# A change to a kernel

A Trainium2 kernel in raw Bass. Each change is traced through the code before it is run; then its result is given, and at the end why.

## The kernel

This version passes the check below. Parts that the changes do not touch are left out, as marked.

~~~python
from contextlib import ExitStack
import concourse.bass as bass
from concourse import mybir
N, D = 1250, 768
LAYERS, HEADS = 3, 4
C = D // HEADS
EDGES = 41250
SLOPE = 0.2
EPS = 1e-05
PT = 125
NT = N // PT
KP = 128
KT = D // KP
LH = LAYERS * HEADS
WD = 25
# ... lines 16 to 27 stand in the diff
XT_AT = (2, 4, 6)
X1_FROM = 8
BANK = 512
COLS = [(c, min(BANK, N - c)) for c in range(0, N, BANK)]
GROUPS = [(g, min(4, NT - g)) for g in range(0, NT, 4)]
X1_STEPS = KT * len(COLS) * KT
HALF = D // 2
HW = C + 1
# ... lines 36 to 39 left out
PARTS = 2 * LAYERS
ASAD_AT = 3
# ... lines 42 to 47 left out
PK = 2 * C // KP
OK = LAYERS * KT
PSLOTS = 5
XSLOTS = 2
VSLOTS = 3
NOBODY = -3.0e38
# ... lines 54 to 63 left out
def gnn_program(nc, x, edges, W_ah, b_ah, W_all, a_all, b_all, W_out, b_out, out):
    f32, f32r, f16, bf16 = mybir.dt.float32, mybir.dt.float32r, mybir.dt.float16, mybir.dt.bfloat16
    i32, u16 = mybir.dt.int32, mybir.dt.uint16
    ALU, ACT, AX = mybir.AluOpType, mybir.ActivationFunctionType, mybir.AxisListType
    ds = bass.ds
# ... lines 69 to 72 left out
    with ExitStack() as ctx:
        def sb(name, shape, dt=f32):
            return ctx.enter_context(nc.sbuf_tensor(name, shape, dt))
        def sem(name):
            return ctx.enter_context(nc.semaphore(name))
        at = {}
# ... lines 79 to 81 left out
        R_CNT = region("R_CNT", 6256)
        R_W = region("R_W", 11440)
        R_X1 = region("R_X1", 7504)
        R_XIN = region("R_XIN", 7680)
        R_MASK = region("R_MASK", 6256)
        R_HOUT = region("R_HOUT", 2 * D)
        R_ROWS = region("R_ROWS", OK * D - 6256 - 2 * D)
        R_EXP = region("R_EXP", 5000)
        assert at["R_W"] == at["R_CNT"] + 4 * 6256
        assert at["R_ROWS"] == at["R_MASK"] + 4 * (6256 + 2 * D)
        def rounded(name, region, start, shape):
            return nc.alloc_sbuf_tensor_at(name, [128, *shape], f32r, offset=at[region] + 4 * start)
        def view(region, start, rows, shape, dt=f32):
            size = 1
            for s in shape:
                size *= s
            words = size * (2 if dt in (f16, bf16, u16) else 4) // 4
            v = region[0:rows, start:start + words]
            if dt != f32:
                v = v.bitcast(dt)
            names = "abcd"[:len(shape)]
            if len(shape) > 1:
                v = v.rearrange(f"p ({' '.join(names)}) -> p {' '.join(names)}",
                                **dict(zip(names[1:], shape[1:])))
            return v, start + words
        cntT, _ = view(R_CNT, 0, PT, (NT, N), u16)
        mask, _ = view(R_MASK, 0, PT, (NT, N), bf16)
        e_int, o = view(R_X1, 0, PT, (GP * GE,), i32)
# ... lines 110 to 118 left out
        x1T, _ = view(R_X1, 0, KP, (KT, N))
        x1_lo = rounded("x1_lo", "R_X1", 0, (KT, N))
        xin, _ = view(R_XIN, 0, PT, (NT, D))
        x1_hi = rounded("x1_hi", "R_XIN", 0, (KT, N))
        xT, o = view(R_W, 4, KP, (KT, N))
        W_ah_sb = []
        for m in range(KT - 1):
            v, o = view(R_W, o, KP, (KT, KP))
            W_ah_sb.append(v)
        stage, o = view(R_ROWS, 0, PT, (NT, RING), f16)
        Wv, o = view(R_ROWS, o, KP, (VSLOTS, D))
# ... lines 130 to 149 stand in the diff
        w_raw = [view(R_W, w_at[n][1], KP, (KT, HALF))[0] for n in range(PARTS)]
        asB, o = view(R_ROWS, 0, KP, (2, N))
        masked, o = view(R_ROWS, o, PT, (2, N), bf16)
        z, o = view(R_ROWS, o, PT, (2, NT, LH))
        uT, _ = view(R_ROWS, o, 2 * LH, (N,))
        prob = [view(R_W, N * i, PT, (N,))[0] for i in range(PSLOTS)]
        hB, _ = view(R_W, 7576, PT, (2, NT, HW))
        uB0, o = view(R_EXP, 0, KP, (2, N))
        expo, _ = view(R_EXP, o, PT, (XSLOTS, N))
        uB1, o = view(R_X1, 0, KP, (2, N))
        uB = [uB0, uB1]
        masked2, o = view(R_X1, o, PT, (TAKEN, N), bf16)
        uT2, o = view(R_X1, o, 2 * LH, (N,))
        z2, o = view(R_X1, o, PT, (2, NT, LH))
        amax_late, _ = view(R_X1, o, PT, (NT,))
        att, o = view(R_XIN, 0, PT, (NT, 2 * C))
        xsT, _ = view(R_XIN, o, KP, (PK, N))
        Wo_sb = nc.alloc_sbuf_tensor_at("Wo_sb", [128, OK, D], f32, offset=at["R_MASK"])[:]
        Wo_hi = rounded("Wo_hi", "R_CNT", 0, (OK, D))
        Wo_lo = rounded("Wo_lo", "R_MASK", 0, (OK, D))
        xs_first, _ = view(R_EXP, 0, KP, (OK, PT))
        xs_raw = [view(R_W, 7576, KP, (OK, PT))[0], view(R_X1, 0, KP, (OK, PT))[0]]
        xs_hi = [rounded("xs_hi0", "R_XIN", 0, (OK, PT)), rounded("xs_hi1", "R_X1", 2504, (OK, PT))]
        xs_lo = [rounded("xs_lo0", "R_XIN", 2256, (OK, PT)), rounded("xs_lo1", "R_X1", 4760, (OK, PT))]
        early = OK - PK
        xres, _ = view(R_W, 9832, PT, (2, D))
        yt, o = view(R_EXP, 2504, PT, (2, D))
        boB, _ = view(R_EXP, o, PT, (D,))
        yo, _ = view(R_XIN, 4512, PT, (2, D))
        h_outs, _ = view(R_HOUT, 0, 128, (2, D))
        h_out = h_outs[0:PT]
        ident = sb("ident", [128, 128])
        ident16 = sb("ident16", [128, 128], f16)
        u_place = sb("u_place", [128, NT * 2 * LH])
        u = u_place[0:PT].rearrange("p (t h) -> p t h", t=NT)
        V = u_place[:, 0:KT * 2 * LH].rearrange("p (k h) -> p k h", k=KT)
        asad = sb("asad", [PT, NT, 2 * LH])
        s08 = sb("s08", [PT, NT, LH])
        s02 = sb("s02", [PT, NT, LH])
        amax = sb("amax", [PT, NT, LH])
        b_ah_sb = sb("b_ah_sb", [KP, KT])
        b_all_sb = sb("b_all_sb", [KP, OK])
        b_pair = sb("b_pair", [KP, PK])
# ... lines 193 to 200 stand in the diff
        epsc = sb("epsc", [PT, 1])
        ps = ctx.enter_context(nc.psum_tensor("ps", [128, 8 * BANK], f32))
        bank = lambda b: ps[:, b * BANK:(b + 1) * BANK]
        def out_at(q, t):
            return t * 256 + (3 * BANK if q == 1 and t >= 4 else 0)
        OWN_FIRST = list(range(4, NT)) + list(range(4))
        names = """edges_in wah_in wah5_in small_in consts_made edges_f reach_sb reachT_ps ab_sb rows_ps table_sb
            xT_ps xT_sb ones_ready win_done acc_free stage_sb mask_mm mask_ready
            more_in more_chain more_read more_ones more_ps more_stage more_mm more_mask
            v_pad v_made v_hi v_lo x1_ps x1_sb x1_lo asad_ps asadT_ps asadT_sb as_stored
# ... lines 211 to 214 left out
        S = {n: sem(n) for n in names}
        x_in = [sem(f"x_in{g}") for g in range(len(GROUPS))]
        win_in = [sem(f"win_in{i}") for i in range(len(BATCHES))]
        asB_in = [sem("asB_in0"), sem("asB_in1")]
# ... lines 219 to 222 left out
        res_in = [sem("res_in0"), sem("res_in1")]
        a_in = [sem(f"a_in{l}") for l in range(LAYERS)]
        wv_in = [sem(f"wv_in{i}") for i in range(VSLOTS)]
        out_stored = [sem("out_stored0"), sem("out_stored1")]
# ... lines 227 to 233 stand in the diff
            return ps[0:PT, w // 2 % 2 * BANK + w % 2 * MC:w // 2 % 2 * BANK + w % 2 * MC + MC]
# ... lines 235 to 270 stand in the diff
                    if (l, k) == (2, 0):
                        sp.wait_ge(S["x1_ps"], KT * len(COLS))
                        sp.dma_start(w_raw[1], w_half(1)).then_inc(S["w_in"], 16)
            def load_as(hh):
                if hh >= 2:
                    sp.wait_ge(S["max_made"], NT * (hh - 1))
                sp.dma_start(asB[:, hh % 2], as_dram[hh:hh + 1].broadcast_to((KP, N))).then_inc(asB_in[hh % 2], 16)
            sp.wait_ge(S["asadT_sb"], 1)
            sp.dma_start(as_dram, asadT[0:LH]).then_inc(S["as_stored"], 16)
            sp.wait_ge(S["as_stored"], 16)
# ... lines 281 to 288 left out
            def load_u(p, q):
                sp.dma_start(uB[q], uu[ds(2 * p + q, 1)].broadcast_to((KP, 2, N))).then_inc(uB_in[q], 16)
            def load_h(p, q):
                for rows in ROWS16:
                    sp.dma_start(hB[rows, q, :, 0:C].rearrange("n t (o c) -> n t o c", o=1),
                                 h_dram.rearrange("(t n) h c -> n t h c", n=PT)[rows, :, ds(2 * p + q, 1)]
# ... lines 295 to 303 left out
            sp.wait_ge(h_stored[0], 32 * (LAYERS * NT // 2 + 1))
            sp.wait_ge(h_stored[1], 32 * (LAYERS * NT // 2 + 1))
# ... lines 306 to 341 left out
            sp.dma_start(boB, b_out.broadcast_to((PT, D))).then_inc(S["bo_in"], 16)
# ... lines 343 to 354 left out
        def _(pool):
            n = [0]
            def link(ins):
                n[0] += 1
                ins.then_inc(S["pchain"], 1)
                pool.wait_ge(S["pchain"], n[0])
            link(nc.gpsimd.memset(ident[:], 0.0))
            link(nc.gpsimd.affine_select(out=ident[:], in_=ident[:], compare_op=ALU.not_equal, fill=1.0,
                                         base=0, pattern=[[-1, 128]], channel_multiplier=1))
            link(nc.gpsimd.iota(win_hi, pattern=[[WD, NW]], base=WD - 1, channel_multiplier=0,
                                allow_small_or_imprecise_dtypes=True))
            link(nc.gpsimd.iota(win_lo, pattern=[[WD, NW]], base=0, channel_multiplier=0,
                                allow_small_or_imprecise_dtypes=True))
            link(nc.gpsimd.iota(to_end, pattern=[[-GE, GP]], base=EDGES, channel_multiplier=-GP * GE,
                                allow_small_or_imprecise_dtypes=True))
            nc.gpsimd.iota(group_end, pattern=[[GE, GP]], base=GE, channel_multiplier=GP * GE,
                           allow_small_or_imprecise_dtypes=True).then_inc(S["consts_made"], 1)
            nc.gpsimd.iota(win_at, pattern=[[MC, NW]], base=0, channel_multiplier=0,
                           allow_small_or_imprecise_dtypes=True).then_inc(S["consts_made"], 1)
# ... lines 374 to 379 stand in the diff
                for k in range(PK):
                    pool.wait_ge(S["attT_sb"], 9 * p + 3 * k + 4)
                    pool.dma_start(xs_dram.rearrange("t p k n -> p k t n")[:, ds(PK * p + k, 1)],
                                   xsT[:, k].rearrange("p (o t n) -> p o t n", o=1, n=PT)).then_inc(S["xs_stored"], 16)
                pool.wait_ge(S["xs_stored"], 16 * PK * (p + 1))
                pool.sem_inc(S["xs_free"], 1)
            pool.sem_inc(S["xs_free"], 1)
            with pool.Fori(0, PAIRS - 2) as p:
# ... lines 388 to 394 left out
        def _(act):
# ... lines 396 to 402 left out
            def counts_out(i):
                act.wait_ge(S["win_done"], 2 * i + 2)
                acc = bank(i % 2)[0:PT, 0:2 * MC].rearrange("p (x j) -> p j x", j=NT)
                nc.scalar.copy(cntT[:, :, 2 * WD * i:2 * WD * (i + 1)], acc).then_inc(S["acc_free"], 1)
                if 2 * WD * i >= RING:
                    act.wait_ge(S["mask_mm"], (2 * WD * (i + 1) - 1 - RING) // PT + 1)
# ... lines 409 to 420 stand in the diff
                act.wait_ge(S["x1_ps"], i + 1)
                nc.scalar.activation(x1T[:, m, o:o + w], bank(5 + i % 3)[:, 0:w], ACT.Relu, bias=b_ah_sb[:, m:m + 1]
                                     ).then_inc(S["x1_sb"], 1)
                nc.scalar.activation(x1_hi[:, m, o:o + w], bank(5 + i % 3)[:, 0:w], ACT.Relu, bias=b_ah_sb[:, m:m + 1]
                                     ).then_inc(S["x1_sb"], 1)
            act.wait_ge(S["small_in"], 32)
            for w in range(NW):
                if w % 2:
                    counts_out(w // 2)
                if w in XT_AT:
                    g = XT_AT.index(w)
                    t0, tw = GROUPS[g]
                    for k in range(KT):
                        i = KT * g + k
                        act.wait_ge(S["xT_ps"], i + 1)
                        nc.scalar.copy(xT[:, k, t0 * PT:(t0 + tw) * PT], bank(5 + i % 3)[:, 0:tw * PT]).then_inc(S["xT_sb"], 1)
                for i in range(x1_upto(w - 1) // KT, x1_upto(w) // KT):
                    x1_out(i)
# ... lines 439 to 455 stand in the diff
                act.wait_ge(S["w_in"], 16 * n + 16)
                nc.scalar.copy(Wl_hi[n][:], w_raw[n]).then_inc(S["w_hi"], 1)
            round_w(0)
            round_w(1)
            def scores_out():
                act.wait_ge(S["v_made"], 2 * HEADS * KT * LAYERS)
                act.wait_ge(S["win_done"], NW)
# ... lines 463 to 468 stand in the diff
                for i, (g, w) in enumerate(GROUPS):
                    act.wait_ge(S["uT_ps"], first + i + 1)
                    nc.scalar.copy(place[:, g * PT:(g + w) * PT], bank(5 + i)[0:2 * LH, 0:w * PT]).then_inc(S["uT_sb"], 1)
            def h_part(n):
                l, c = n // 2, n % 2
                for t in range(NT):
# ... lines 475 to 478 left out
                    nc.scalar.copy(h_out[:, slot, t % 2 * HALF:(t % 2 + 1) * HALF],
                                   bank((2 * c + t) % 4)[0:PT, 0:HALF]).then_inc(S["h_sb"], 1)
# ... lines 481 to 487 left out
                    if t == NT - 1 and n + 2 < PARTS:
                        act.dma_start(w_raw[n + 2], w_half(n + 2)).then_inc(S["w_in"], 16)
                    if t == ROUND_AT and 1 <= n < PARTS - 1:
# ... lines 491 to 496 stand in the diff
                p, r = p + r // (2 * NT), r % (2 * NT)
                n = 2 * NT * p + r
                act.wait_ge(S["x_ready"], n + 1)
                act.wait_ge(S["p_used"], n + 1)
                act.wait_ge(S["scores_ready"], 1)
                nc.scalar.activation(prob[r % PSLOTS], expo[:, r % XSLOTS], ACT.Exp,
                                     bias=s02[:, r % NT, ds(2 * p + r // NT, 1)]).then_inc(S["exp_done"], 1)
            act.sem_inc(S["exp_done"], XSLOTS)
            act.sem_inc(S["out_evac"], NT + 1)
            act.sem_inc(S["attT_sb"], 1)
            for n in range(PARTS):
                h_part(n)
            def head_out(p, q):
# ... lines 510 to 512 left out
                for t in range(NT):
                    o = out_at(q, t)
                    nc.scalar.activation(att[:, t, q * C:(q + 1) * C], ps[0:PT, o:o + C], ACT.Copy,
                                         scale=rinv[:, q, t:t + 1]).then_inc(S["out_evac"], 1)
            def features(p, k):
                if k == 0:
                    act.wait_ge(S["xs_free"], p + 1)
                    nc.scalar.copy(b_pair[:], b_all_sb[:, ds(PK * p, PK)]).then_inc(S["b_pair_sb"], 1)
                    act.wait_ge(S["b_pair_sb"], p + 1)
                for i, (g, w) in enumerate(GROUPS):
                    act.wait_ge(S["attT_ps"], 9 * p + 3 * k + i + 2)
                    nc.scalar.activation(xsT[:, k, g * PT:(g + w) * PT], bank(5 + i)[:, 0:w * PT], ACT.Relu,
# ... lines 525 to 569 left out
        def _(dve):
            n = [0]
            def link(ins):
                n[0] += 1
                ins.then_inc(S["chain"], 1)
                dve.wait_ge(S["chain"], n[0])
            nc.vector.memset(epsc[:], EPS)
            dve.wait_ge(S["edges_in"], 16)
            link(nc.vector.tensor_copy(e_f, e_int))
            groups = e_f.rearrange("p (g e) -> p g e", e=GE)
            link(nc.vector.tensor_reduce(highest, groups, axis=AX.X, op=ALU.max))
            link(nc.vector.tensor_reduce(lowest, groups, axis=AX.X, op=ALU.min))
            dve.wait_ge(S["consts_made"], 1)
            over_w = lambda v: v.unsqueeze(1).broadcast_to((PT, NW, GP))
            over_g = lambda v: v.unsqueeze(2).broadcast_to((PT, NW, GP))
            nc.vector.tensor_tensor(reaches[:, 0], over_w(highest), over_g(win_lo), ALU.is_ge)
            link(nc.vector.tensor_tensor(reaches[:, 1], over_g(win_hi), over_w(lowest), ALU.is_ge))
            nc.vector.tensor_tensor(reaches[:, 0], reaches[:, 0], over_w(to_end), ALU.mult)
            link(nc.vector.tensor_tensor(reaches[:, 1], reaches[:, 1], over_w(group_end), ALU.mult))
# ... lines 589 to 591 left out
            link(nc.vector.tensor_reduce(ab[:, 0:2], bank(2)[0:NW, 0:256].rearrange("p (w c) -> p w c", w=2)[:, :, 0:PT],
                                         axis=AX.X, op=ALU.max))
            nc.vector.tensor_tensor(ab[:, 2:3], ab[:, 0:1], ab[:, 1:2], ALU.add).then_inc(S["ab_sb"], 1)
# ... lines 595 to 624 stand in the diff
                    one_hots(keys[:, w], ones[:, w % ONES]).then_inc(S["ones_ready"], 1)
                if i == 0:
                    link(nc.vector.tensor_reduce(longest[0:1, 0:1], bank(3)[0:1, NW:2 * NW], axis=AX.X, op=ALU.max))
# ... lines 628 to 697 stand in the diff
            link(nc.vector.tensor_scalar(s02[:], asad[:, :, 0:LH], SLOPE, None, ALU.mult))
            dve.sem_inc(S["scores_ready"], 1)
            dve.wait_ge(S["mask_ready"], 2 * NT + 1)
            for hh in range(DEFER):
                dve.wait_ge(asB_in[hh % 2], 16 * (hh // 2 + 1))
                for b in range(NT):
# ... lines 704 to 708 left out
                    nc.vector.tensor_tensor_reduce(out=masked[:, i % 2], in0=mask[:, b], in1=asB[0:PT, hh % 2], scale=1.0,
                                                   scalar=NOBODY, op0=ALU.add, op1=ALU.max,
                                                   accum_out=amax[:, b, hh:hh + 1]).then_inc(S["max_made"], 1)
            def shifts(h0, h1, z):
# ... lines 713 to 715 left out
                link(nc.vector.tensor_tensor(z0, amax[:, :, h0:h1], ad, ALU.add))
                link(nc.vector.tensor_scalar(z1, z0, SLOPE, None, ALU.mult))
                link(nc.vector.tensor_tensor(z0, z0, z1, ALU.max))
                link(nc.vector.tensor_scalar(z1, ad, SLOPE, None, ALU.mult))
                link(nc.vector.tensor_tensor(u[:, :, h0:h1], ad, z0, ALU.subtract))
                link(nc.vector.tensor_tensor(u[:, :, LH + h0:LH + h1], z1, z0, ALU.subtract))
                dve.sem_inc(S["amax_done"], 1)
            for w in range(2):
                link(nc.vector.memset(u[:, :, w * LH + DEFER:(w + 1) * LH], 0.0))
            shifts(0, DEFER, z)
            def exponent_tile(p, r):
# ... lines 727 to 732 left out
                nc.vector.scalar_tensor_tensor(out=expo[:, r % XSLOTS], in0=uB[q][0:PT, 0],
                                               scalar=s08[:, r % NT, ds(2 * p + q, 1)], in1=uB[q][0:PT, 1],
                                               op0=ALU.add, op1=ALU.max).then_inc(S["x_ready"], 1)
                if r % NT == NT - 1:
                    dve.wait_ge(S["x_ready"], n + 1)
                    dve.sem_inc(S["u_used"], 1)
# ... lines 739 to 758 left out
            def late_max(pp, e, j):
                b = e * TAKEN + j
                nc.vector.tensor_tensor_reduce(out=masked2[:, j], in0=mask[:, b], in1=asB[0:PT, pp], scale=1.0,
                                               scalar=NOBODY, op0=ALU.add, op1=ALU.max,
                                               accum_out=amax_late[:, b:b + 1]).then_inc(S["max_made"], 1)
# ... lines 764 to 788 left out
            dve.sem_inc(S["late_moved"], 1)
# ... lines 790 to 817 left out
            for t in range(NT):
# ... lines 819 to 823 left out
                ins = nc.vector.tensor_tensor(yt[:, i].rearrange("p (c f) -> p c f", c=2), y_ps,
                                              boB.rearrange("p (c f) -> p c f", c=2), ALU.add)
# ... lines 826 to 828 left out
                nc.vector.scalar_tensor_tensor(out=yt[:, i], in0=yt[:, i], scalar=0.0, in1=xres[:, i],
                                               op0=ALU.max, op1=ALU.add).then_inc(S["res_used"], 1)
# ... lines 831 to 833 left out
                link(ins)
                nc.vector.bn_aggr(mv[:, i], stats[:].rearrange("p c s -> p (c s)")).then_inc(S["stat_done"], 1)
                dve.wait_ge(S["std_done"], t + 1)
                link(nc.vector.reciprocal(rstd[:, i, 1:2], rstd[:, i, 0:1]))
                if t >= 2:
                    dve.wait_ge(out_stored[i], 32 * (t // 2))
                nc.vector.tensor_scalar(yo[:, i], yt[:, i], mv[:, i, 0:1], rstd[:, i, 1:2], ALU.subtract,
                                        ALU.mult).then_inc(S["yo_ready"], 1)
        @block.tensor
        def _(pe):
            mm = nc.tensor.matmul
            pe.wait_ge(S["consts_made"], 4)
            pe.wait_ge(S["reach_sb"], 1)
            for w in range(2):
                ins = nc.tensor.transpose(bank(2)[0:NW, w * 128:w * 128 + PT], reach[:, w], ident[0:PT, 0:PT])
            ins.then_inc(S["reachT_ps"], 1)
            pe.wait_ge(S["ab_sb"], 1)
# ... lines 851 to 861 stand in the diff
                    pe.wait_ge(S["acc_free"], w // 2 - 1)
                    pe.wait_ge(S["stage_sb"], w // 2 - 1)
                pe.wait_ge(S["ones_ready"], w + 1)
                edge_products(acc_cols(w), ones[:, w % ONES], w % 2 == 0, False)
# ... lines 866 to 874 stand in the diff
                t0, w = GROUPS[g]
                pe.wait_ge(x_in[g], 32)
                for k in range(KT):
# ... lines 878 to 880 left out
                    for t in range(w):
                        ins = nc.tensor.transpose(bank(5 + i % 3)[:, t * PT:(t + 1) * PT],
                                                  xin[:, t0 + t, k * KP:(k + 1) * KP], ident[0:PT, 0:PT])
                    ins.then_inc(S["xT_ps"], 1)
            def x1_step(s):
# ... lines 886 to 892 left out
                ins = mm(bank(5 + i % 3)[:, 0:w], W_ah_sb[m][:, k], xT[:, k, o:o + w], start=(k == 0), stop=(k == KT - 1))
                if k == KT - 1:
                    ins.then_inc(S["x1_ps"], 1)
            for w in range(NW):
# ... lines 897 to 899 left out
                for s in range(x1_upto(w - 1), x1_upto(w)):
                    x1_step(s)
                for b in range(NT - 1):
# ... lines 903 to 929 stand in the diff
                pe.wait_ge(S["v_pad"], 2)
                pe.wait_ge(S["v_hi"], 1)
                pe.wait_ge(S["v_lo"], 1)
                for i, (o, w) in enumerate(COLS):
                    for k in range(KT):
                        for n, (vv, xx) in enumerate(((V_hi, x1_hi), (V_lo, x1_hi), (V_hi, x1_lo))):
                            ins = mm(bank(4 + i)[:, 0:w], vv[:, k], xx[:, k, o:o + w],
                                     start=(k == 0 and n == 0), stop=(k == KT - 1 and n == 2))
                ins.then_inc(S["asad_ps"], 1)
            def scores_turn():
                pe.wait_ge(S["asadT_sb"], 1)
                for t in range(NT):
# ... lines 942 to 949 stand in the diff
                pe.wait_ge(S["w_hi"], n + 1)
                if n > 0:
                    pe.wait_ge(S["w_lo"], n + 1)
                for t in range(NT):
                    pe.wait_ge(S["h_sb"], NT * n + t + 1)
                    for k in range(KT):
# ... lines 956 to 958 left out
                        for i, (xx, ww) in enumerate(((x1_hi, Wl_hi), (x1_hi, Wl_lo), (x1_lo, Wl_hi))):
                            ins = mm(bank((2 * c + t) % 4)[0:PT, 0:HALF], xx[:, k, t * PT:(t + 1) * PT], ww[n][:, k],
                                     start=(k == 0 and i == 0), stop=(k == KT - 1 and i == 2))
                    ins.then_inc(S["h_ps"], 1)
                    if n == 0 and t == ASAD_AT:
# ... lines 964 to 969 stand in the diff
                pe.wait_ge(S["amax_done"], count)
                for i, (g, w) in enumerate(GROUPS):
                    for tt in range(w):
                        ins = nc.tensor.transpose(bank(5 + i)[0:2 * LH, tt * PT:(tt + 1) * PT], u[:, g + tt],
# ... lines 974 to 979 left out
            pe.sem_inc(S["attT_ps"], 1)
            def tile(p, r):
# ... lines 982 to 986 left out
                for t in OWN_FIRST:
# ... lines 988 to 994 left out
                    ins = mm(ps[0:PT, o:o + HW], prob[r % PSLOTS][:, t * PT:(t + 1) * PT], hB[:, q, j],
                             start=(j == 0 and t % 2 == 0), stop=(j == NT - 1), skip_group_check=True)
# ... lines 997 to 1039 left out
            pe.sem_inc(S["y_ps"], 1)
# ... lines 1041 to 1060 left out
def kernel(**inputs):
# ... lines 1062 to 1066 left out
    edges = np.full((2, EPAD), -1, np.int32)
# ... lines 1068 to 1087 left out
~~~

## The check

Each version is built for the chip and then run in the instruction-level simulator with its race detector on. The run must end, and the outputs must be finite and agree with the reference within bounds. A version can fail by a data race, a semaphore race, a deadlock, NaN or inf, wrong values, a read of memory that it has not written, or a refusal by the build. The simulator fills memory that was never written with NaN and refuses most reads of bytes that still belong to an earlier tile. The race detector takes semaphore waits and drains, with what follows from them, as order. Queue order serves between TensorE's matmuls and transposes, except in the row-tile case below; on another engine it does not order a compute instruction's write after an earlier compute instruction's read, whatever the distance. It also counts as data races, when nothing orders them, two engines on one PSUM bank and 32-partition quadrant, reads included; two matmuls from different row tiles of one tiling mode into one bank and quadrant; and two Pool instructions in which different Q7 cores both read or both write the same 16 partitions, the cores being counted from each operand's start partition. A wait on an engine's compute instruction covers its earlier compute instructions. Most reads of SBUF or PSUM bytes last written under another tensor's name are refused, padding included.

## Change 1, to the kernel above

~~~diff
--- before.py
+++ after.py
@@ -16,12 +16,13 @@
 NW = N // WD
 MC = NT * WD
 CPW = 8
-EPR = 4
+EPR = 2
 SLOT = KP * CPW
 EPAD = 2 * EDGES + 2 * SLOT
 GE = 33
 GP = EDGES // (PT * GE)
 PASSES = -(-EDGES // SLOT)
+BLOCKS = CPW // EPR * 3
 BATCHES = [(0, 2), (2, 8), (8, 18), (18, 28), (28, 38), (38, NW)]
 ONES = 2
 RING = 250
@@ -130,20 +131,19 @@
         aB, o = view(R_ROWS, o, KP, (2, D))
         v, o = view(R_ROWS, o, KP, (KT, KP))
         W_ah_sb.append(v)
-        ones, o = view(R_EXP, 0, KP, (ONES, 2 * 3 * PT * EPR), f16)
+        ones, o = view(R_EXP, 0, KP, (ONES, BLOCKS * PT * EPR), f16)
         e8, o = view(R_EXP, o, KP, (NW, 2, CPW), i32)
-        keys, o = view(R_EXP, o, KP, (NW, 2 * 3 * EPR), f16)
+        keys, o = view(R_EXP, o, KP, (NW, BLOCKS * EPR), f16)
         cols, o = view(R_EXP, o, KP, (PT * EPR,), f16)
         win_at, o = view(R_EXP, o, KP, (NW,))
-        Wa, _ = view(R_EXP, o, KP, (2, C), bf16)
-        most = max(z - a for a, z in BATCHES)
-        e8f, o = view(R_HOUT, 0, KP, (most, 2, CPW))
-        tile_no, o = view(R_HOUT, o, KP, (most, 2, EPR))
-        place, o = view(R_HOUT, o, KP, (most, 2, EPR))
-        zeros, o = view(R_HOUT, o, KP, (KP - 2 * LH,))
-        V_hi = rounded("V_hi", "R_EXP", 0, (KT, KP))
-        V_lo = rounded("V_lo", "R_EXP", KT * KP, (KT, KP))
-        asadT, _ = view(R_EXP, 2 * KT * KP, 2 * LH, (N,))
+        Wa, o = view(R_EXP, o, KP, (2, C), bf16)
+        key_room_more, o = view(R_EXP, o, KP, (4 * CPW,))
+        key_room, _ = view(R_HOUT, 0, KP, (4 * CPW * max(z - a for a, z in BATCHES),))
+        stage_more, _ = view(R_EXP, BLOCKS * PT * EPR // 2, PT, (NT, PT), f16)
+        zeros, _ = view(R_W, 7112, KP, (KP - 2 * LH,))
+        V_hi = rounded("V_hi", "R_W", 9808, (KT, KP))
+        V_lo = rounded("V_lo", "R_W", 9808 + KT * KP, (KT, KP))
+        asadT, _ = view(R_ROWS, 2 * N, 2 * LH, (N,))
         w_at = [(0, 7504)] + [(4808, 2504), (0, 7504)] * 2 + [(4808, 2504)]
         Wl_hi = [rounded(f"Wl_hi{n}", "R_W", w_at[n][0], (KT, HALF)) for n in range(PARTS)]
         Wl_lo = [rounded(f"Wl_lo{n}", "R_W", w_at[n][1], (KT, HALF)) for n in range(PARTS)]
@@ -193,8 +193,9 @@
         rsum = sb("rsum", [PT, 2, NT])
         rinv = sb("rinv", [PT, 2, NT])
         ab = sb("ab", [NW, 3])
-        longest = sb("longest", [1, 2], i32)
-        table = sb("table", [1, NW + 1], i32)
+        longest = sb("longest", [1, 4], i32)
+        table = sb("table", [1, NW + 2], i32)
+        block_no = sb("block_no", [1, NW], i32)
         stats = sb("stats", [PT, 2, 6])
         mv = sb("mv", [PT, 2, 2])
         rstd = sb("rstd", [PT, 2, 2])
@@ -227,7 +228,10 @@
         block = ctx.enter_context(nc.Block())
         def passes(eng):
             eng.wait_ge(S["table_sb"], 2)
-            return eng.value_load(table[0:1, NW:NW + 1], min_val=1, max_val=PASSES)
+            return (eng.value_load(table[0:1, NW:NW + 1], min_val=1, max_val=PASSES),
+                    eng.value_load(table[0:1, NW + 1:NW + 2], min_val=1, max_val=NW))
+        def block_of(eng, w):
+            return eng.value_load(block_no[0:1, ds(w, 1)], min_val=0, max_val=NT - 1)
         def w_half(n):
             return W_all[n // 2].rearrange("(k p) f -> p k f", p=KP)[:, :, n % 2 * HALF:(n % 2 + 1) * HALF]
         def acc_cols(w):
@@ -235,36 +239,38 @@
         @block.sync
         def _(sp):
             sp.dma_start(e_int, edges[0:1, 0:EDGES].rearrange("o (p e) -> p (o e)", p=PT)).then_inc(S["edges_in"], 16)
+            sp.dma_start(aB.rearrange("p w f -> p (w f)"),
+                         a_all[0:1].rearrange("l w f -> l (w f)").broadcast_to((KP, 2 * D))).then_inc(a_in[0], 16)
+            for k in range(VSLOTS):
+                sp.dma_start(Wv[:, k], W_all[0, k * KP:(k + 1) * KP]).then_inc(wv_in[k], 16)
             sp.dma_start(b_ah_sb[:], b_ah).then_inc(S["small_in"], 16)
             sp.dma_start(b_all_sb[:], b_all).then_inc(S["small_in"], 16)
+            def load_v(l, k):
+                i = KT * l + k
+                sp.wait_ge(S["v_made"], 2 * HEADS * (i - VSLOTS + 1))
+                sp.dma_start(Wv[:, i % VSLOTS], W_all[l, k * KP:(k + 1) * KP]).then_inc(wv_in[i % VSLOTS], 16)
             sp.wait_ge(S["table_sb"], 1)
             for i, (w0, w1) in enumerate(BATCHES):
                 with sp.Fori(w0, w1) as w:
                     start = sp.value_load(table[0:1, ds(w, 1)], min_val=0, max_val=EDGES)
                     sp.dma_start(e8[:, ds(w, 1)].rearrange("p o s i -> p (o s) i"),
                                  edges[:, ds(start, SLOT)].rearrange("s (p i) -> p s i", i=CPW)).then_inc(win_in[i], 16)
-                if i == 0:
-                    sp.dma_start(aB.rearrange("p w f -> p (w f)"),
-                                 a_all[0:1].rearrange("l w f -> l (w f)").broadcast_to((KP, 2 * D))).then_inc(a_in[0], 16)
-                if 1 <= i <= VSLOTS:
-                    sp.dma_start(Wv[:, i - 1], W_all[0, (i - 1) * KP:i * KP]).then_inc(wv_in[i - 1], 16)
-            more = passes(sp)
-            with sp.Fori(1, more) as t:
-                with sp.Fori(0, NW) as w:
-                    sp.wait_ge(S["more_read"], (t - 1) * NW + w + 1)
+                if i == 2:
+                    for k in range(VSLOTS, 2 * VSLOTS):
+                        load_v(0, k)
+            more, each = passes(sp)
+            with sp.Fori(0, more) as t:
+                with sp.Fori(0, each) as w:
+                    sp.wait_ge(S["more_read"], t * NW + w + 1)
                     start = sp.value_load(table[0:1, ds(w, 1)], min_val=0, max_val=EDGES)
-                    sp.dma_start(e8[:, 0], edges[:, ds(start + t * SLOT, SLOT)].rearrange("s (p i) -> p s i", i=CPW)
+                    sp.dma_start(e8[:, 0], edges[:, ds(start + t * SLOT + SLOT, SLOT)].rearrange("s (p i) -> p s i", i=CPW)
                                  ).then_inc(S["more_in"], 16)
-            for l in range(LAYERS):
-                if l > 0:
-                    sp.wait_ge(S["v_made"], 2 * HEADS * KT * l)
-                    sp.dma_start(aB.rearrange("p w f -> p (w f)"),
-                                 a_all[l:l + 1].rearrange("l w f -> l (w f)").broadcast_to((KP, 2 * D))).then_inc(a_in[l], 16)
+            for l in range(1, LAYERS):
+                sp.wait_ge(S["v_made"], 2 * HEADS * KT * l)
+                sp.dma_start(aB.rearrange("p w f -> p (w f)"),
+                             a_all[l:l + 1].rearrange("l w f -> l (w f)").broadcast_to((KP, 2 * D))).then_inc(a_in[l], 16)
                 for k in range(KT):
-                    i = KT * l + k
-                    if i >= VSLOTS:
-                        sp.wait_ge(S["v_made"], 2 * HEADS * (i - VSLOTS + 1))
-                        sp.dma_start(Wv[:, i % VSLOTS], W_all[l, k * KP:(k + 1) * KP]).then_inc(wv_in[i % VSLOTS], 16)
+                    load_v(l, k)
                     if (l, k) == (1, 1):
                         sp.wait_ge(S["x1_ps"], KT * len(COLS) // 2)
                         sp.dma_start(w_raw[0], w_half(0)).then_inc(S["w_in"], 16)
@@ -374,6 +380,8 @@
             nc.gpsimd.iota(cols.rearrange("p (q c) -> p q c", c=EPR), pattern=[[1, PT], [0, EPR]], base=0,
                            channel_multiplier=0, allow_small_or_imprecise_dtypes=True).then_inc(S["consts_made"], 1)
             nc.gpsimd.tensor_copy(ident16[:], ident[:]).then_inc(S["consts_made"], 1)
+            nc.gpsimd.iota(block_no[:].rearrange("o (b i) -> o b i", b=NT), pattern=[[1, NT], [0, NW // NT]], base=0,
+                           channel_multiplier=0).then_inc(S["consts_made"], 1)
             pool.wait_ge(S["h_ps"], NT * (PARTS - 1))
             nc.gpsimd.memset(hB[:, :, :, C:HW], 1.0).then_inc(S["hB_ones"], 1)
             def store_pair(p):
@@ -409,12 +417,12 @@
                 o = 2 * WD * i % RING
                 nc.scalar.activation(stage[:, :, o:o + 2 * WD], acc, ACT.Relu, bias=1.0, scale=-1.0
                                      ).then_inc(S["stage_sb"], 1)
-            def mask_out(out, signal):
+            def mask_out(out, first, signal):
                 flat = out.rearrange("p o n -> p (o n)")
                 nc.scalar.activation(flat[:, 0:8 * PT].rearrange("p (b n) -> p b n", b=2),
-                                     ps[0:PT, 2 * BANK:4 * BANK].rearrange("p (b n) -> p b n", b=2)[:, :, 0:4 * PT],
+                                     ps[0:PT, first * BANK:(first + 2) * BANK].rearrange("p (b n) -> p b n", b=2)[:, :, 0:4 * PT],
                                      ACT.Copy, scale=NOBODY).then_inc(signal, 1)
-                nc.scalar.activation(flat[:, 8 * PT:N], bank(4)[0:PT, 0:2 * PT], ACT.Copy, scale=NOBODY
+                nc.scalar.activation(flat[:, 8 * PT:N], bank(first + 2)[0:PT, 0:2 * PT], ACT.Copy, scale=NOBODY
                                      ).then_inc(signal, 1)
             def x1_out(i):
                 m, (o, w) = i // len(COLS), COLS[i % len(COLS)]
@@ -439,17 +447,10 @@
                 for b in range(NT - 1):
                     if block_after(b) == w:
                         act.wait_ge(S["mask_mm"], b + 1)
-                        mask_out(mask[:, b:b + 1], S["mask_ready"])
+                        mask_out(mask[:, b:b + 1], 2, S["mask_ready"])
             x1_out(x1_upto(NW - 1) // KT)
             act.wait_ge(S["mask_mm"], NT)
-            mask_out(mask[:, NT - 1:NT], S["mask_ready"])
-            act.sem_inc(S["more_mask"], 1)
-            more = passes(act)
-            with act.Fori(1, more) as t:
-                with act.Fori(0, NT) as b:
-                    act.wait_ge(S["more_mm"], (t - 1) * NT + b + 2)
-                    mask_out(mask[:, ds(b, 1)], S["more_mask"])
-            act.sem_inc(S["mask_ready"], 1)
+            mask_out(mask[:, NT - 1:NT], 2, S["mask_ready"])
             for i in range(x1_upto(NW - 1) // KT + 1, KT * len(COLS)):
                 x1_out(i)
             def round_w(n):
@@ -463,6 +464,15 @@
                 nc.scalar.copy(V_hi[:, :, 0:2 * LH], V).then_inc(S["v_hi"], 1)
                 act.wait_ge(S["asad_ps"], 1)
                 nc.scalar.copy(asadT, ps[0:2 * LH, 4 * BANK:4 * BANK + N]).then_inc(S["asadT_sb"], 1)
+            def more_masks():
+                act.sem_inc(S["more_mask"], 1)
+                act.wait_ge(S["consts_made"], 5)
+                more, each = passes(act)
+                with act.Fori(0, more) as t:
+                    with act.Fori(0, each) as w:
+                        act.wait_ge(S["more_mm"], t * NW + w + 2)
+                        mask_out(mask[:, ds(block_of(act, w), 1)], 4, S["more_mask"])
+                act.sem_inc(S["mask_ready"], 1)
             act.sem_inc(h_stored[0], 32)
             act.sem_inc(h_stored[1], 32)
             def shifts_out(first, place):
@@ -491,6 +501,8 @@
                         round_w(n + 1)
                     if n == 0 and t == ASAD_AT:
                         scores_out()
+                    if n == 0 and t == ASAD_AT + 1:
+                        more_masks()
                     if t == U_AT and n == PARTS - 1:
                         shifts_out(0, uT)
             def exp_tile(p, r):
@@ -595,30 +607,51 @@
             dve.wait_ge(S["rows_ps"], 1)
             nc.vector.tensor_scalar(table[0:1, 0:NW], bank(3)[0:1, 0:NW], -1.0, float(EDGES), ALU.mult, ALU.add
                                     ).then_inc(S["table_sb"], 1)
-            def key_columns(raw, out, first, count, link):
-                d, s = e8f[:, 0:count, 0], e8f[:, 0:count, 1]
-                j, t = tile_no[:, 0:count], place[:, 0:count]
+            def reduce_v(l, k):
+                i = KT * l + k
+                if k == 0:
+                    dve.wait_ge(a_in[l], 16)
+                dve.wait_ge(wv_in[i % VSLOTS], 16 * (i // VSLOTS + 1))
+                for w in range(2):
+                    for h in range(HEADS):
+                        m = 2 * HEADS * i + HEADS * w + h
+                        col = w * LH + l * HEADS + h
+                        if m >= 2:
+                            dve.wait_ge(S["v_made"], m - 1)
+                        nc.vector.tensor_tensor_reduce(out=Wa[:, m % 2], in0=Wv[:, i % VSLOTS, h * C:(h + 1) * C],
+                                                       in1=aB[:, w, h * C:(h + 1) * C], scale=1.0, scalar=0.0,
+                                                       op0=ALU.mult, op1=ALU.add, accum_out=V[:, k, col:col + 1]
+                                                       ).then_inc(S["v_made"], 1)
+            def key_columns(raw, out, first, count, room, link):
+                wide = count * CPW
+                e8f = room[:, 0:2 * wide].rearrange("p (w s i) -> p w s i", w=count, s=2)
+                d, s = e8f[:, :, 0], e8f[:, :, 1]
+                j = room[:, 2 * wide:3 * wide].rearrange("p (w h c) -> p w h c", w=count, c=EPR)
+                t = room[:, 3 * wide:4 * wide].rearrange("p (w h c) -> p w h c", w=count, c=EPR)
                 halves = lambda v: v.rearrange("p w (h c) -> p w h c", c=EPR)
-                k3 = out.rearrange("p w (h g c) -> p w h g c", h=2, g=3)
-                link(nc.vector.tensor_copy(e8f[:, 0:count], raw))
+                k3 = out.rearrange("p w (h g c) -> p w h g c", g=3, c=EPR)
+                link(nc.vector.tensor_copy(e8f, raw))
                 link(nc.vector.tensor_scalar(j.rearrange("p w h c -> p w (h c)"), s, 1.0 / PT, 0.5 / PT - 0.5, ALU.mult, ALU.add))
                 link(nc.vector.tensor_scalar(j, j, MAGIC, -MAGIC, ALU.add, ALU.add))
                 nc.vector.scalar_tensor_tensor(out=k3[:, :, :, 2], in0=j, scalar=-float(PT), in1=halves(s),
                                                op0=ALU.mult, op1=ALU.add)
                 link(nc.vector.scalar_tensor_tensor(out=t, in0=halves(d), scalar=float(NT), in1=j, op0=ALU.mult, op1=ALU.add))
-                at = first.unsqueeze(2).broadcast_to((KP, count, 2 * EPR)).rearrange("p w (h c) -> p w h c", c=EPR)
+                at = first.unsqueeze(2).broadcast_to((KP, count, CPW)).rearrange("p w (h c) -> p w h c", c=EPR)
                 link(nc.vector.tensor_tensor(k3[:, :, :, 0], t, at, ALU.subtract))
                 link(nc.vector.tensor_scalar(k3[:, :, :, 1], k3[:, :, :, 0], -float(PT), None, ALU.add))
             def one_hots(key, slot):
-                blocks = 2 * 3
+                blocks = BLOCKS
                 return nc.vector.tensor_tensor(
                     slot.rearrange("p (b q c) -> p b q c", b=blocks, c=EPR),
                     cols.unsqueeze(1).broadcast_to((KP, blocks, PT * EPR)).rearrange("p b (q c) -> p b q c", c=EPR),
                     key.rearrange("p (b c) -> p b c", c=EPR).unsqueeze(2).broadcast_to((KP, blocks, PT, EPR)), ALU.is_equal)
+            dve.sem_inc(S["more_read"], 1)
+            for k in range(VSLOTS):
+                reduce_v(0, k)
             dve.wait_ge(S["consts_made"], 3)
             for i, (w0, w1) in enumerate(BATCHES):
                 dve.wait_ge(win_in[i], 16 * (w1 - w0))
-                key_columns(e8[:, w0:w1], keys[:, w0:w1], win_at[:, w0:w1], w1 - w0, link)
+                key_columns(e8[:, w0:w1], keys[:, w0:w1], win_at[:, w0:w1], w1 - w0, key_room, link)
                 for w in range(w0, w1):
                     if w >= ONES:
                         dve.wait_ge(S["win_done"], w - ONES + 1)
@@ -628,70 +661,59 @@
                     link(nc.vector.tensor_scalar(longest[0:1, 1:2], longest[0:1, 0:1], SLOT - 1 - EDGES, None, ALU.add))
                     link(nc.vector.tensor_scalar(longest[0:1, 0:1], longest[0:1, 1:2], SLOT.bit_length() - 1, None,
                                                  ALU.logical_shift_right))
-                    nc.vector.tensor_scalar(table[0:1, NW:NW + 1], longest[0:1, 0:1], 1, None, ALU.max
-                                            ).then_inc(S["table_sb"], 1)
-            dve.wait_ge(S["table_sb"], 2)
-            dve.wait_ge(S["win_done"], NW)
-            dve.wait_ge(S["acc_free"], NW // 2)
-            dve.wait_ge(S["stage_sb"], NW // 2)
-            dve.wait_ge(S["mask_mm"], NT)
-            dve.sem_inc(S["more_read"], 1)
-            more = passes(dve)
-            with dve.Fori(1, more) as t:
-                with dve.Fori(0, NT) as b:
-                    nth_block = (t - 1) * NT + b
-                    for i in range(NW // NT):
-                        w = b * (NW // NT) + i
-                        nth = nth_block * (NW // NT) + i
+                    link(nc.vector.tensor_scalar(longest[0:1, 2:3], longest[0:1, 0:1], -1, None, ALU.add))
+                    link(nc.vector.tensor_scalar(longest[0:1, 3:4], longest[0:1, 2:3], 1, NW - 1, ALU.min, ALU.mult))
+                    nc.vector.tensor_scalar(table[0:1, NW:NW + 1], longest[0:1, 2:3], 1, None, ALU.max)
+                    link(nc.vector.tensor_scalar(table[0:1, NW + 1:NW + 2], longest[0:1, 3:4], 1, None, ALU.add))
+                    dve.sem_inc(S["table_sb"], 1)
+            def more_counts():
+                dve.wait_ge(S["consts_made"], 5)
+                dve.wait_ge(S["stage_sb"], NW // 2)
+                dve.wait_ge(S["acc_free"], NW // 2)
+                more, each = passes(dve)
+                with dve.Fori(0, more) as t:
+                    with dve.Fori(0, each) as w:
+                        nth = t * NW + w
                         done = [0]
                         def step(ins):
                             done[0] += 1
                             ins.then_inc(S["more_chain"], 1)
                             dve.wait_ge(S["more_chain"], nth * MORE_STEPS + done[0])
                         dve.wait_ge(S["more_in"], nth * 16 + 16)
-                        key_columns(e8[:, 0:1], keys[:, 0:1], win_at[:, ds(w, 1)], 1, step)
+                        key_columns(e8[:, 0:1], keys[:, 0:1], win_at[:, ds(w, 1)], 1, key_room_more, step)
                         dve.sem_inc(S["more_read"], 1)
                         one_hots(keys[:, 0], ones[:, 0]).then_inc(S["more_ones"], 1)
                         dve.wait_ge(S["more_ps"], nth + 1)
                         part = cntT[:, :, ds(w * WD, WD)]
-                        step(nc.vector.tensor_tensor(part, bank(0)[0:PT, 0:MC].rearrange("p (x j) -> p j x", j=NT), part, ALU.add))
-                    dve.wait_ge(S["more_mm"], nth_block + 1)
-                    nc.vector.tensor_scalar(stage[:, :, 0:PT], cntT[:, :, ds(b * PT, PT)], 0.0, None, ALU.is_equal
-                                            ).then_inc(S["more_stage"], 1)
-            def reduce_v(l):
-                dve.wait_ge(a_in[l], 16)
-                for k in range(KT):
-                    i = KT * l + k
-                    dve.wait_ge(wv_in[i % VSLOTS], 16 * (i // VSLOTS + 1))
-                    for w in range(2):
-                        for h in range(HEADS):
-                            m = 2 * HEADS * i + HEADS * w + h
-                            col = w * LH + l * HEADS + h
-                            if m >= 2:
-                                dve.wait_ge(S["v_made"], m - 1)
-                            nc.vector.tensor_tensor_reduce(out=Wa[:, m % 2], in0=Wv[:, i % VSLOTS, h * C:(h + 1) * C],
-                                                           in1=aB[:, w, h * C:(h + 1) * C], scale=1.0, scalar=0.0,
-                                                           op0=ALU.mult, op1=ALU.add, accum_out=V[:, k, col:col + 1]
-                                                           ).then_inc(S["v_made"], 1)
+                        acc = bank(7)[0:PT, 256:256 + MC].rearrange("p (x j) -> p j x", j=NT)
+                        step(nc.vector.tensor_tensor(part, acc, part, ALU.add))
+                        dve.wait_ge(S["more_mm"], nth + 1)
+                        nc.vector.tensor_scalar(stage_more, cntT[:, :, ds(block_of(dve, w) * PT, PT)], 0.0, None,
+                                                ALU.is_equal).then_inc(S["more_stage"], 1)
             def rest_w(n):
                 dve.wait_ge(S["w_hi"], n + 1)
                 nc.vector.tensor_tensor(Wl_lo[n][:], w_raw[n], Wl_hi[n][:].bitcast(f32), ALU.subtract
                                         ).then_inc(S["w_lo"], 1)
-            link(nc.vector.memset(zeros, 0.0))
-            for pad in (V_hi, V_lo):
-                nc.vector.tensor_copy(pad[:, :, 2 * LH:KP], zeros.unsqueeze(1).broadcast_to((KP, KT, KP - 2 * LH))).then_inc(S["v_pad"], 1)
-            reduce_v(0)
-            reduce_v(1)
+            for k in range(VSLOTS, KT):
+                reduce_v(0, k)
+            for k in range(KT):
+                reduce_v(1, k)
             for m in range(KT):
                 dve.wait_ge(S["x1_sb"], 2 * len(COLS) * (m + 1))
                 nc.vector.tensor_tensor(x1_lo[:, m], x1T[:, m], x1_hi[:, m].bitcast(f32), ALU.subtract
                                         ).then_inc(S["x1_lo"], 1)
             rest_w(0)
-            reduce_v(2)
+            link(nc.vector.memset(zeros, 0.0))
+            for pad in (V_hi, V_lo):
+                nc.vector.tensor_copy(pad[:, :, 2 * LH:KP], zeros.unsqueeze(1).broadcast_to((KP, KT, KP - 2 * LH))
+                                      ).then_inc(S["v_pad"], 1)
+            for k in range(KT):
+                reduce_v(2, k)
             dve.wait_ge(S["v_hi"], 1)
             nc.vector.tensor_tensor(V_lo[:, :, 0:2 * LH], V, V_hi[:, :, 0:2 * LH].bitcast(f32), ALU.subtract
                                     ).then_inc(S["v_lo"], 1)
             rest_w(1)
+            more_counts()
             dve.wait_ge(S["asadT_ps"], 1)
             link(nc.vector.tensor_copy(asad[:], bank(7)[0:PT, 0:NT * 2 * LH].rearrange("p (t h) -> p t h", t=NT)))
             nc.vector.tensor_scalar(s08[:], asad[:, :, 0:LH], 1.0 - SLOPE, None, ALU.mult)
@@ -851,11 +873,11 @@
             mm(bank(3)[0:1, 0:NW], ab[:, 0:1], ident[0:NW, 0:NW], start=True, stop=True)
             mm(bank(3)[0:1, NW:2 * NW], ab[:, 2:3], ident[0:NW, 0:NW], start=True, stop=True).then_inc(S["rows_ps"], 1)
             def edge_products(acc, ones, first, last):
-                o = ones.rearrange("p (h g q c) -> p h g q c", h=2, g=3, c=EPR)
-                for h in range(2):
+                o = ones.rearrange("p (h g q c) -> p h g q c", g=3, q=PT, c=EPR)
+                for h in range(CPW // EPR):
                     for c in range(EPR):
                         ins = mm(acc, o[:, h, 2, :, c], o[:, h, 0:2, :, c].rearrange("p g q -> p (g q)"),
-                                 start=(first and h == 0 and c == 0), stop=(last and h == 1 and c == EPR - 1), skip_group_check=True)
+                                 start=(first and h == 0 and c == 0), stop=(last and h == CPW // EPR - 1 and c == EPR - 1), skip_group_check=True)
                 return ins
             def window(w):
                 if w % 2 == 0 and w >= 4:
@@ -866,9 +888,9 @@
                 mm(acc_cols(w).rearrange("p (x j) -> p x j", j=NT)[:, :, w * WD // PT], ident16[0:PT, 0:PT],
                    ident16[0:PT, w * WD % PT:w * WD % PT + WD], start=False, stop=True, skip_group_check=True
                    ).then_inc(S["win_done"], 1)
-            def mask_block(b, part, signal):
+            def mask_block(part, first, signal):
                 for j in range(NT):
-                    o = (2 + j // 4) * BANK + j % 4 * PT
+                    o = (first + j // 4) * BANK + j % 4 * PT
                     ins = mm(ps[0:PT, o:o + PT], part[:, j], ident16[0:PT, 0:PT], start=True, stop=True)
                 ins.then_inc(signal, 1)
             def xT_group(g):
@@ -903,27 +925,13 @@
                     if block_after(b) == w:
                         pe.wait_ge(S["stage_sb"], (5 * b + 4) // 2 + 1)
                         pe.wait_ge(S["mask_ready"], 2 * b)
-                        mask_block(b, stage[:, :, b % 2 * PT:(b % 2 + 1) * PT], S["mask_mm"])
+                        mask_block(stage[:, :, b % 2 * PT:(b % 2 + 1) * PT], 2, S["mask_mm"])
             half_way = KT * (x1_upto(NW - 1) // KT + 1)
             for s in range(x1_upto(NW - 1), half_way):
                 x1_step(s)
             pe.wait_ge(S["stage_sb"], NW // 2)
             pe.wait_ge(S["mask_ready"], 2 * (NT - 1))
-            mask_block(NT - 1, stage[:, :, (NT - 1) % 2 * PT:((NT - 1) % 2 + 1) * PT], S["mask_mm"])
-            pe.sem_inc(S["more_mm"], 1)
-            pe.wait_ge(S["acc_free"], NW // 2)
-            pe.wait_ge(S["stage_sb"], NW // 2)
-            pe.wait_ge(S["mask_ready"], 2 * NT)
-            more = passes(pe)
-            with pe.Fori(1, more) as t:
-                with pe.Fori(0, NT) as b:
-                    nth_block = (t - 1) * NT + b
-                    for i in range(NW // NT):
-                        pe.wait_ge(S["more_ones"], nth_block * (NW // NT) + i + 1)
-                        edge_products(bank(0)[0:PT, 0:MC], ones[:, 0], True, True).then_inc(S["more_ps"], 1)
-                    pe.wait_ge(S["more_stage"], nth_block + 1)
-                    pe.wait_ge(S["more_mask"], 2 * nth_block + 1)
-                    mask_block(b, stage[:, :, 0:PT], S["more_mm"])
+            mask_block(stage[:, :, (NT - 1) % 2 * PT:((NT - 1) % 2 + 1) * PT], 2, S["mask_mm"])
             for s in range(half_way, X1_STEPS):
                 x1_step(s)
             def scores():
@@ -942,8 +950,22 @@
                     ins = nc.tensor.transpose(bank(7)[0:PT, t * 2 * LH:(t + 1) * 2 * LH], asadT[:, t * PT:(t + 1) * PT],
                                               ident[0:2 * LH, 0:2 * LH])
                 ins.then_inc(S["asadT_ps"], 1)
+            def more_counts():
+                pe.sem_inc(S["more_mm"], 1)
+                more, each = passes(pe)
+                with pe.Fori(0, more) as t:
+                    with pe.Fori(0, each) as w:
+                        nth = t * NW + w
+                        pe.wait_ge(S["more_ones"], nth + 1)
+                        edge_products(bank(7)[0:PT, 256:256 + MC], ones[:, 0], True, True).then_inc(S["more_ps"], 1)
+                        pe.wait_ge(S["more_stage"], nth + 1)
+                        pe.wait_ge(S["more_mask"], 2 * nth + 1)
+                        mask_block(stage_more, 4, S["more_mm"])
             pe.sem_inc(S["h_sb"], 4)
             pe.sem_inc(S["p_used"], PSLOTS)
+            pe.wait_ge(S["acc_free"], NW // 2)
+            pe.wait_ge(S["stage_sb"], NW // 2)
+            pe.wait_ge(S["mask_ready"], 2 * NT)
             pe.wait_ge(S["x1_sb"], 2 * KT * len(COLS))
             def h_part(n):
                 c = n % 2
@@ -964,6 +986,7 @@
                         scores()
                     if n == 0 and t == ASAD_AT + 1:
                         scores_turn()
+                        more_counts()
                     if t == U_AT and n == PARTS - 1:
                         shifts(1)
             def shifts(count):
~~~

### Trace

1. Hunks in order.
 - Constants: EPR 4→2, BLOCKS = 12.
 - Layout: `key_room_more` and `stage_more` in R_EXP; `key_room` in R_HOUT; `zeros`, `V_hi`, `V_lo` in R_W; `asadT` in R_ROWS.
 - `longest`, `table`, `block_no` sizes; `passes` returns two values; new `block_of`.
 - SP: aB and Wv loads early, `load_v`, extra loop from 0 with `each`.
 - Pool: iota of `block_no`, `consts_made` to 5.
 - ACT: `mask_out` gets `first`; extra loop becomes `more_masks` at n=0, t=ASAD_AT+1, banks 4-6.
 - DVE: `reduce_v(l, k)`, `key_columns` room, table values, `more_counts` after `rest_w(1)`.
 - PE: `edge_products` shape, `mask_block` banks, `more_counts` after `scores_turn`, bank 7 columns 256-505.

2. Space in R_EXP, in words: ones 3000, e8 800 (3800), keys 600 (4400), cols 125 (4525), win_at 50 (4575), Wa 192 (4767), room 32 (4799), against 5000. `stage_more` starts at 12*125*2/2 = 1500, so it covers 1500..2125, inside `ones[:, 1]`. Window 49 was the last reader of that slot; DVE's `wait_ge(S["stage_sb"], NW // 2)` implies win_done 50. It fits and is ordered.

3. R_W: xT takes 4..7504 and the five W_ah blocks 7504..11344. V_hi takes 9808..10576 and V_lo 10576..11344, over W_ah 3 and 4. `zeros` at 7112..7216 lies over xT. DVE writes the pads after `x1_sb` reached 36, which implies all x1 matmuls ended. Wl_lo0 and w_raw[0] end at 9808, and Wl_hi1/Wl_lo1 end at 7112. hB overlaps V, but its ones wait for h_ps 50, and part 0's scores matmuls come before that. Closed.

4. R_ROWS: `asadT` is 2500..3750, over Wv (1250..3554) and aB (3554..5090). ACT writes it after `v_made` 144, every reduction. `masked` reuses exactly 2500..3750: DVE has passed `asadT_ps`, and `asB_in` follows SP's `wait_ge(S["as_stored"], 16)`. Both readers are done.

5. Shapes with EPR=2: k3 has 24 = 4*3*2; halves 8 = 4*2; one_hots 12*125*2 = 3000; `edge_products` issues 4*2 = 8 matmuls, g step 250 = 125*2, so (g q) merges. `room` for 12 windows is 4*8*12 = 384 words. Each operand stays at three free dimensions. ACT's h_out over `key_room` comes after win_done 50, hence after the last key_columns.

6. Loop counts. `longest[2]` is passes−1. With windows averaging 41250/50 = 825 edges below SLOT 1024, passes is probably 1: table[NW] = max(0,1) = 1, each = min(0,1)*49+1 = 1. The new `Fori(0, more)` makes one trip, with w=0. With two passes, more = 1 and each = 50. So at least one extra trip always runs, in every engine that has the loop.

7. Bounds of the DMA: 41250 + 40*1024 + 1024 + 1024 = 84258, against EPAD 84548. In the dummy trip window 0 reads edges 1024..2047; if these lie past window 0, their keys miss 0..249 and the counts gain nothing.

8. The dummy trip by hand. SP: `more_read` ≥ 1, set before the batches; `table_sb` 2 comes after batch 0 read e8[:, 0], so the overwrite is ordered. DVE: more_in 16, six steps plus the add are 7. The constant MORE_STEPS is left out, but the old loop also had 6+1. more_ones 1, PE writes bank 7, more_ps 1, DVE adds. DVE: `more_mm` ≥ 1 from PE's sem_inc, writes stage_more, more_stage 1. PE: more_mask ≥ 1 from ACT's sem_inc, mask_block into banks 4-6, more_mm 2. ACT: waits 0+2, two activations, more_mask 3. The trip terminates.

9. PSUM. Do banks 4-6 conflict with asadT's copy? `scores_turn` waits `asadT_sb` 1, so no. Bank 7: transposes use columns 0..239, the counts 256..505; the start flag clears bits, not data (PSUM page), so asad survives for the later DVE read. h_part uses banks 0-3 only. ACT reads 4-6 while DVE reads only 7. No collision.

10. `block_no`: iota gives w//5; ACT and DVE both wait consts_made 5 before `value_load`. Written before it is read.

11. What if two passes were needed? SP at w=1 would wait more_read 2, raised by DVE's more_counts, which follows `reduce_v(1, k)` waiting for a_in[1], which SP issues after its loop. That is a cycle. It needs a span above 1024; the draw is not printed, and the average of 825 points away from it. A possible hang, depending on the input.

12. Who holds the readers of the rewritten mask? ACT writes it in `mask_out(mask[:, ds(block_of(act, w), 1)], 4, S["more_mask"])`, signalling only more_mask. Next comes `act.sem_inc(S["mask_ready"], 1)`, with no wait for more_mask 3 between. DVE reads `in0=mask[:, b]`, b=0 first, behind `dve.wait_ge(S["mask_ready"], 2 * NT + 1)`. The first 20 increments come from the original mask_outs; the 21st is this separate sequencer increment. The Trainium skill's PSUM page says that an increment on a sequencer instruction waits only for earlier instructions to be dispatched, not completed. So 21 can arrive while the activations still write mask[:, 0].

13. Could another edge close it? DVE never waits for more_mask. Its more_mm wait in the trip is ≥ 1, before the rewrite. asadT_ps precedes more_counts on PE. asB_in descends from asadT_sb and as_stored, both before more_masks. The steps inside `shifts` come later. Lines 704-708 are left out, but they were not changed, and the printed signals offer no completion of the rewrite. The code itself guards such increments elsewhere: `dve.wait_ge(S["x_ready"], n + 1)` stands before `dve.sem_inc(S["u_used"], 1)`.

14. Remaining places: SP's `load_v(0, 3..5)` wait v_made 8, 16, 24, which the three reductions before the batches supply, so no cycle. `load_v(l, k)` keeps the slot order, and Wa's m−1 wait continues across the split.

15. Weighing: the mask race exists with one trip, as the drawn input most likely gives, and its missing edge does not depend on timing. The SP/DVE cycle needs an oversize window. Space, PSUM and shapes close. The forecast is a data race on mask between ACT's rewrite of block 0 and DVE's first maximum; the residual doubt is whether the detector credits a standalone `sem_inc` with completion.

Verdict before the run: it fails with a data race (chance of passing: 20 in 100).

### Result

The version failed with a data race.

~~~text
RaceCondition: Single-core race (core 0)
READ(R_MASK) without proper synchronization with prior op WRITE(R_MASK) which is Activation instruction #150, but this READ is only synchronized with Activation instructions through #148.
Prior Instruction I-974 : ACT Activation out=[dt.bfloat16@R_MASK_set:R[Activation_tmp_972][[12512, 125], [1, 1000]]] in=[dt.float32@ps_set+2048:[[4096, 125], [512, 2], [1, 500]], 0, -300000000000000000000000000000000000000, 0] func=ActivationFunctionType.Copy  update:S[more_mask]++1
Current Instruction I-2553 : DVE TENSOR_TENSOR_REDUCE_ADD_MAX wait:S[asB_in0]>=16 out=[dt.bfloat16@R_ROWS_set+5000:[[12064, 125], [1, 1250]], dt.float32@amax_set:[[120, 125], [1, 1]]] in=[dt.bfloat16@R_MASK_set:[[12512, 125], [1, 1250]], dt.float32@R_ROWS_set:[[6032, 125], [1, 1250]], -300000000000000000000000000000000000000, 1] isa_opcode=174 verify=True op_name=TENSOR_TENSOR_REDUCE_ADD_MAX rd1_en=True subdim=0 shape=CustomDveShape.TTSS imm2=0.0 row=2 perf_max=0 stateful=False 
~~~

## Trying a fix

Step 12 found this. The message's Activation #150 (I-974) writes R_MASK from ps+2048, bank 4, and signals only `more_mask`; DVE's I-2553 is ordered only through #148. ACT must await both rewrites' completion before its `mask_ready` increment; waiting inside the loop fits any trip count.

~~~diff
--- before.py
+++ after.py
@@ -473,4 +473,5 @@
                         act.wait_ge(S["more_mm"], t * NW + w + 2)
                         mask_out(mask[:, ds(block_of(act, w), 1)], 4, S["more_mask"])
+                        act.wait_ge(S["more_mask"], 2 * (t * NW + w) + 3)
                 act.sem_inc(S["mask_ready"], 1)
             act.sem_inc(h_stored[0], 32)
~~~

`more_mask` starts at 1 and gains 2 per trip, so 3 in the first trip is reachable by the two activations just issued. The standalone `mask_ready` increment then follows their completion, and DVE's wait for 21 inherits it. The same edge orders ACT's reads of banks 5 and 6 before PE's transposes in `shifts`, through `amax_done`. The new count adds no cycle. The risk left is a later overlap in the moved layout that this race hid. Chance of passing: 82 in 100.

The patched version passed the check.

The run confirms that waiting for both activations before the `mask_ready` increment removes the race; the patched version was not run on a chip. The patch cures it, giving up only ACT's running ahead of its own rewrite.

"ACT must await" is too strong: a DVE wait on `more_mask` inside its extra loop would serve too. SP's extra loop, still ahead of the `a_in[1]` load, needs moving for inputs in which a window spans more than 1024 edges (step 11).

## Why change 1 failed

The deciding rule is in the Trainium skill's PSUM page: a sequencer increment waits for dispatch, not completion.

The old tail had the same bare increment, but it stood before ACT's last `x1_out` calls, and DVE waits for their `x1_sb` increments before it reads the mask; that wait covers ACT's earlier mask writes.

The missing order exists on a chip too. In the one-trip case the rewrite likely stores the same mask values, and with more trips this version would hang first, so actual damage is unclear (not run).

The trace in hindsight. Steps 6, 12 and 13 decided it. The message settles step 15's doubt: the detector does not credit the standalone `sem_inc` with completion.

One side number is wrong. Step 3 says "Wl_hi1/Wl_lo1 end at 7112": `Wl_hi1` does (4808 + 2304), `Wl_lo1` ends at 4808 (2504 + 2304). Its conclusion stands.

Step 6's single pass and step 7's harmless edges rest on an input that is not printed; steps 8 and 13 touch left-out lines. Step 11's cycle was not reached.

To carry over. When a bare engine `sem_inc` is to publish writes, check that the reader is held until those writes complete. A wait on their completion count before that increment does it, and so does an increment attached to the last write or a wait by the reader itself on their completion count.
